# A change to a kernel

A Trainium2 kernel in raw Bass. Each change is traced through the code before it is run; then its result is given, and at the end why.

## The inputs

From the reference program:

~~~python
kernel_name = 'mk_prb_d1_jaxref_r8_b5fa3d'
~~~

The reference program's inputs, by name, type and shape:

~~~text
L0_attn_x: float32 [16, 256, 256]
L0_attn_gamma: float32 [256]
L0_attn_beta: float32 [256]
L0_attn_W1: float32 [128, 256]
L0_attn_b1: float32 [128]
L0_attn_W2: float32 [64, 128]
L0_attn_b2: float32 [64]
L0_attn_W3: float32 [1, 64]
L0_attn_b3: float32 [1]
L0_attn_Wqkv: float32 [192, 256]
L0_attn_bqkv: float32 [192]
L0_attn_Wout: float32 [256, 64]
L0_attn_bout: float32 [256]
L0_ffn_router: float32 [256, 8]
L0_ffn_w_up_gate: float32 [8, 256, 352]
L0_ffn_w_down: float32 [8, 176, 256]
L0_ffn_shared_w_up_gate: float32 [256, 1408]
L0_ffn_shared_w_down: float32 [704, 256]
~~~

## The kernel

This version passes the check below. Parts that the changes do not touch are left out, as marked.

~~~python
import concourse.bass as bass
from concourse import mybir
from contextlib import ExitStack
def lsn_attention_moe_block(
    nc: bass.Bass,
    x_d: bass.AP,
    gamma_d: bass.AP,
    beta_d: bass.AP,
    w1t_d: bass.AP,
    b1_d: bass.AP,
    w2t_d: bass.AP,
    b2_d: bass.AP,
    w3_d: bass.AP,
    b3_d: bass.AP,
    wqkvt_d: bass.AP,
    bqkv_d: bass.AP,
    woutt_d: bass.AP,
    bout_d: bass.AP,
    router_d: bass.AP,
    wug_d: bass.AP,
    wdn_d: bass.AP,
    swug_d: bass.AP,
    swdn_d: bass.AP,
    out_d: bass.AP,
):
# ... lines 26 to 28 left out
    ALU = mybir.AluOpType
    ACT = mybir.ActivationFunctionType
    AX = mybir.AxisListType.X
    ds = bass.ds
    P = 128
    NB, S, D = x_d.shape
    DC = D // P
    NT = NB * S // P
    HALVES = S // P
    F1, G2 = w2t_d.shape
    KD = woutt_d.shape[0]
    HEADS, HD = 32, KD // 32
    TOPK = max(1, int(S * 0.1))
    ROUNDS = (TOPK + 7) // 8
    EPS = 1e-5
    SCALE = float(HD) ** -0.5
    E = router_d.shape[1]
    TOKENS = NB * S
    CAP = -(-TOKENS * 2 * 5 // (E * 4))
    SLOTS = E * CAP
    I = wdn_d.shape[1]
    TAIL = 64
    IM = I - TAIL
    J = swdn_d.shape[0]
    JC = (J - TAIL) // P
    LOWEST = -3.0e38
    UNIT = 4
    STEP_ROWS = 2 * UNIT
    STEPS = P // STEP_ROWS
    BSTEPS = HALVES * STEPS
    R1 = 4
    R2 = 8
    L3_BEHIND = 4
    NPE = CAP // P
    GPE = NPE // 2
    GB = 2 * GPE
    CT = 4
    NCH = NT // CT
    BEHIND = 3
    XE = 4
    IDLE = 1200
    RING = 4
    AHEAD = 2
    x_t = x_d.rearrange("b (h p) d -> p (b h) d", p=P)
    out_t = out_d.rearrange("b (h p) d -> p (b h) d", p=P)
    kv_dram = nc.dram_tensor("kv_rows", (TOKENS, 2 * KD), f32, kind="Internal").ap()
    slot_dram = nc.dram_tensor("slot_inputs", (SLOTS, D), f32, kind="Internal").ap()
    xn_dram = nc.dram_tensor("xn_rows", (P, TOKENS // P, D), f32, kind="Internal").ap()
    yslot_dram = nc.dram_tensor("slot_outputs", (SLOTS, D), f32, kind="Internal").ap()
    ctx = ExitStack()
    with ctx:
        def sb(name, shape, dt=f32):
            return ctx.enter_context(nc.sbuf_tensor(name, shape, dt))
        def sem(name):
            return ctx.enter_context(nc.semaphore(name))
# ... lines 84 to 95 left out
        earlier = sb("earlier", [P, P])
# ... lines 97 to 102 left out
        ARENA = 39584
# ... lines 104 to 106 left out
        def halves(name, n, *dims):
            pair = []
            for half in ("high", "low"):
                pair.append(nc.alloc_sbuf_tensor_at(f"{name}_{half}", [P, *dims], f32r, offset=arena_at + 4 * taken[0]))
                part(n)
            return pair
        def under(n, *dims):
            taken[0] -= n
            return part(n, *dims)
        def part(n, *dims):
            at = taken[0]
            taken[0] = at + n
            assert taken[0] <= ARENA
            view = arena[:, at:at + n]
            if len(dims) == 1:
                return view.rearrange("p (a b) -> p a b", a=dims[0])
            if len(dims) == 2:
                return view.rearrange("p (a b c) -> p a b c", a=dims[0], b=dims[1])
            return view
        h_both = part(2 * TOKENS, 2)
        hneg, hb = (h_both[:, k:k + 1, :].rearrange("p o n -> p (o n)") for k in range(2))
        rows_base = taken[0]
        r1 = part(R1 * STEP_ROWS * S, R1, STEP_ROWS)
        taken[0] += 4096
        attn_base = taken[0]
        kvg = part(2 * TOPK * 2 * KD, 2, TOPK)
        prod_at = taken[0]
        prod = part(TOPK * KD).rearrange("p (h r d) -> p h r d", h=HEADS, r=TOPK)
        taken[0] = prod_at
        pv = part(TOPK * KD).rearrange("p (h r d) -> p h r d", h=HEADS, r=TOPK)
        pexp = part(TOPK * HEADS, HEADS)
        sums = arena[:, taken[0]:taken[0] + KD + HEADS]
        sc = part(TOPK * HEADS, HEADS)
        z1 = part(S)
        z_both = part(HALVES * S, HALVES)
# ... lines 142 to 144 left out
        KEPT = ARENA - NT * D
# ... lines 146 to 152 left out
        gidx = sb("gidx", [P, 2, ROUNDS * 8], u32)
        smax = sb("smax", [P, HEADS])
        srec = sb("srec", [P, HEADS])
        off_diag = sb("off_diag", [P, HALVES, S])
        taken[0] = rows_base + R1 * STEP_ROWS * S
        kvs = part(HALVES * 2 * KD, HALVES)
        zeros = part(SLOTS // P * D // NB)
# ... lines 160 to 175 left out
        FIRST_PUT = 9
        early_rows = []
        taken[0] = attn_base
        for i in range(FIRST_PUT):
            if i == TOPK * 2 * KD // (HALVES * D):
                taken[0] = prod_at
            early_rows.append(part(HALVES * D, HALVES))
        assert taken[0] <= prod_at + TOPK * (KD + 2 * HEADS)
        taken[0] = attn_base + TOPK * 2 * KD
        logits = part(NT * E, NT)
# ... lines 186 to 225 left out
        xnb = part(CT * D, CT)
        hTs_r = [halves(f"hTs{i}", 512, 512) for i in range(RING)]
        xT_r.append(halves("xT1", DC * 512, DC, 512))
        ys = [part(CT * 2 * D, CT, 2) for _ in range(2)]
        fin = [part(CT * D, CT) for _ in range(2)]
        assert taken[0] <= experts_end
        xstage = sb("xstage", [P, HALVES, D])
        istage = sb("istage", [P, HALVES * 2], u32)
        sgs = [xstage[:, :, :].rearrange("p h d -> p (h d)"), off_diag[:, :, :].rearrange("p h s -> p (h s)")]
        sge.append(xstage[:, :, :])
        ps = ctx.enter_context(nc.psum_tensor("ps", [P, 8, 512], f32))
        ps_t1 = ps[:, 0, :].rearrange("p (c s) -> p c s", c=DC)
        ps_t2 = ps[:, 1, :].rearrange("p (c s) -> p c s", c=DC)
        ps_h = ps[:, 2, 0:S]
        ps_qkv = ps[:, 3, :].rearrange("p (h n) -> p h n", h=HALVES)
        ps_logit = ps[:, 4, 0:HALVES * E].rearrange("p (h n) -> p h n", h=HALVES)
        ps_before = ps[:, 7, 0:NT * E].rearrange("p (t e) -> p t e", e=E)
        ps_count = ps[:, 7, NT * E:2 * NT * E].rearrange("p (t e) -> p t e", e=E)
        PS2 = 3
        def ps_l2(n):
            return ps[:, 2 * (n % PS2):2 * (n % PS2) + 2, :]
        ps_query = ps[:, 7, 0:KD]
        ps_smax = ps[:, 7, KD:KD + HEADS]
        ps_sim = ps[:, 6, :].rearrange("p (h n) -> p h n", h=HALVES)
        def ps_xt(g):
            bank = (7, 4)[g] if g < 2 else 6 + g % 2
            return ps[:, bank, :].rearrange("p (c n) -> p c n", c=DC)
        def ps_gate(g):
            return ps[0:IM, 2 * (g % 2), 0:256]
        def ps_up(g):
            return ps[0:IM, 2 * (g % 2) + 1, 0:256]
        def ps_tail(g):
            return ps[:, 2 * (g % 2), 256:512]
        def ps_down(g):
            return ps[:, 4 + g % 2, :].rearrange("p (n d) -> p n d", n=2)
        first_loaded = sem("first_loaded")
        late_loaded = sem("late_loaded")
        x_loaded = sem("x_loaded")
        made = sem("made")
        ln_step = [sem(f"ln{r + 1}_step") for r in range(2)]
        rstd_ready = [sem(f"rstd{r + 1}_ready") for r in range(2)]
        logits_ready = sem("logits_ready")
        logits_saved = sem("logits_saved")
        t1_ready = sem("t1_ready")
# ... lines 270 to 274 left out
        qkv_ready = sem("qkv_ready")
        qkv_saved = sem("qkv_saved")
        kv_stored = sem("kv_stored")
        staged = sem("staged")
        early_staged = [sem(f"early_staged{i}") for i in range(FIRST_PUT)]
        xT1_kept = sem("xT1_kept")
        slots_zeroed = sem("slots_zeroed")
        route_step = sem("route_step")
        hot_ready = sem("hot_ready")
        dlog_ready = sem("dlog_ready")
        exp_routed = sem("exp_routed")
        counts_ready = sem("counts_ready")
        route_done = sem("route_done")
        scattered = sem("scattered")
        rested = sem("rested")
        r1_dve = sem("r1_dve")
        r1_act = sem("r1_act")
        l2_done = sem("l2_done")
        r2_done = sem("r2_done")
        l3_done = sem("l3_done")
        last_copied = sem("last_copied")
        sim_taken = sem("sim_taken")
        topk_step = sem("topk_step")
        idx_ready = sem("idx_ready")
        gathered = [sem(f"gathered{h}") for h in range(HALVES)]
        attn_step = sem("attn_step")
        query_moved = sem("query_moved")
        exp_ready = sem("exp_ready")
        xe_loaded = [sem(f"xe_loaded{i}") for i in range(XE)]
        wug_loaded = [sem(f"wug_loaded{i}") for i in range(2)]
        wdn_loaded = [sem(f"wdn_loaded{i}") for i in range(2)]
        xn_spilled = sem("xn_spilled")
        we_high = [sem(f"we_high{i}") for i in range(2)]
        we_low = [sem(f"we_low{i}") for i in range(2)]
        xt_done = sem("xt_done")
        xt_high = sem("xt_high")
        xt_low = sem("xt_low")
        gu_done = sem("gu_done")
        silu_done = sem("silu_done")
        mul_done = sem("mul_done")
        h_high = sem("h_high")
        h_low = sem("h_low")
        down_done = sem("down_done")
# ... lines 318 to 337 left out
        resid_ready = sem("resid_ready")
        prep_step = sem("prep_step")
        out_ready = sem("out_ready")
        down_taken = sem("down_taken")
        out_stored = [sem(f"out_stored{i}") for i in range(2)]
        START = 1
        started = [*ln_step, logits_ready, logits_saved, t1_ready, t2_ready, xT1s_ready, xn2T_ready, h_saved, qkv_ready, qkv_saved, kv_stored,
                   xT1_kept]
        FIRST_CONSTS, LATE_CONSTS = 16 * (5 + 2 * DC), 16 * 7
        LN = [3 * HALVES + 2, 3 * HALVES + 1]
        TS = 3 * ROUNDS - 1
        SUBBED, PV_DONE = 4, 5
        AS = PV_DONE + 4
        MADE = 11 + HALVES
        ROWS_AHEAD = 2
        LAG = 3
        GATHER_AT = 9
        PREP = 2 * CT
        SM = JC + 1
        SLOTS_S = NCH * SM
        GROUPS = BSTEPS // 2
        COPY = 17
        def dve_rows(s):
            return (6, 7, 6, 3, 3, 7, 5, 4, 5, 2, 7, 6, 2, 2, 3, 6)[s % STEPS]
        def h_rows(b, k):
            h = h_both[:, k:k + 1, b * S:(b + 1) * S] if b < NB - 1 else h_last[:, k:k + 1, :]
            return h.rearrange("p o n -> p (o n)")
        passed = {name: sem(f"{name}_passed") for name in ("dve", "pe", "pool")}
        def wait_alone(eng, name, what, value):
            eng.wait_ge(what, value)
            eng.sem_inc(passed[name], 1)
        UG_HIGH = {GPE * e - 3: e for e in range(1, E)}
        UG_LOW = {GPE * e - 2: e for e in range(1, E)}
        DN_HIGH = {GPE * e: e for e in range(1, E)}
        DN_LOW = {GPE * e + 1: e for e in range(1, E)}
        ALL = GB * (E // 2)
        EXP_AT = 0
        SWUG_HIGH, SWUG_LOW = {29: 0, 31: 1}, {32: 0, 34: 1}
        SWDN_HIGH, SWDN_LOW = 34, 37
        EXP_GROUP = {5: NT - 4, 25: NT - 3}
        TOKENS_HIGH, TOKENS_LOW = 36, 38
        EXP_SLOT = {10: NT - 2, 33: NT - 1}
        def expert_gate_up(i):
            return [(wug[i], *(h[:, :, :] for h in wug_r[i]))]
        def expert_down(i):
            return [(wdn[i][rows, m, :], *(h[rows, m, :] for h in wdn_r[i])) for m, rows in enumerate((slice(0, IM), slice(TAIL, 2 * TAIL)))]
        def expert_activations(g):
            return [(rows, sge[g % 3][rows, m, :], *(h[rows, m, :] for h in hTe_r[g % BEHIND]))
                    for m, rows in enumerate((slice(0, IM), slice(TAIL, 2 * TAIL)))]
        def slot_rows(m):
            return slice(0, P) if m < JC else slice(KD, KD + TAIL)
        def ps_heads():
            return ps[0:KD, 3, :]
        def ps_out(n, tiles=1):
            return ps[:, 4 + n:4 + n + tiles, 0:D]
        block = ctx.enter_context(nc.Block())
        @block.sync
        def _(sp):
            def load_x(b):
                sp.dma_start(xn1[:, ds(b * HALVES, HALVES), :], x_t[:, ds(b * HALVES, HALVES), :]).then_inc(x_loaded, 16)
            def load_const(dst, src, done):
                sp.dma_start(dst, src).then_inc(done, 16)
# ... lines 400 to 423 left out
            LOADS = 4
# ... lines 425 to 428 left out
            def store_batch(b):
                sp.dma_start(zv[:, ds(b, 1), :].rearrange("p k n -> p (k n)"), zeros).then_inc(slots_zeroed, 16)
                sp.wait_ge(ln_step[0], START + (b + 1) * LN[0])
                sp.dma_start(xn_dram[:, ds(b * HALVES, HALVES), :], xn1[:, ds(b * HALVES, HALVES), :]).then_inc(xn_spilled, 16)
                sp.wait_ge(qkv_saved, START + b * 2 + 2)
                sp.dma_start(kv_dram[ds(b * S, S), :].rearrange("(h p) n -> p h n", p=P), kvs)\
                  .then_inc(kv_stored, 16)
# ... lines 436 to 439 left out
            with sp.Fori(NB - LOADS, NB) as b:
                store_batch(b)
            sp.wait_ge(route_done, 1)
            sp.wait_ge(xn_spilled, 16 * NB)
            for i in range(FIRST_PUT):
                sp.dma_start(early_rows[i], xn_dram[:, i * HALVES:(i + 1) * HALVES, :]).then_inc(early_staged[i], 16)
            def stage(i):
                sp.dma_start(xstage[:, 0, :], xn_dram[:, ds(i + FIRST_PUT * HALVES, 1), :].rearrange("p o d -> p (o d)")).then_inc(staged, 16)
                sp.dma_start(istage[:, 0:2], slot_put[:, ds((i + FIRST_PUT * HALVES) * 2, 2)]).then_inc(staged, 16)
# ... lines 449 to 452 left out
            sp.wait_ge(last_copied, 1)
            sp.wait_ge(r1_dve, (NB - 1) * BSTEPS)
            sp.wait_ge(r1_act, (NB - 1) * BSTEPS)
            def expert_rows(dram, g):
                return dram[ds(g // GPE * CAP, CAP), :].rearrange("(p n) d -> p n d", p=P)[:, 2 * (g % GPE):2 * (g % GPE) + 2, :]
            def load_gate_up(e):
                sp.dma_start(wug[e % 2], wug_d[ds(e, 1), :, :].rearrange("o (c p) m -> p (o c) m", p=P)).then_inc(wug_loaded[e % 2], 16)
            def load_down(e):
                raw = wdn[e % 2]
                sp.dma_start(raw[0:IM, 0, :], wdn_d[ds(e, 1), 0:IM, :].rearrange("o p d -> p (o d)"))\
                  .then_inc(wdn_loaded[e % 2], 16)
                sp.dma_start(raw[TAIL:2 * TAIL, 1, :], wdn_d[ds(e, 1), IM:I, :].rearrange("o p d -> p (o d)"))\
                  .then_inc(wdn_loaded[e % 2], 16)
            def load_slots(g):
                sp.dma_start(xe[g % XE], expert_rows(slot_dram, g)).then_inc(xe_loaded[g % XE], 16)
            def store_group(g):
                sp.wait_ge(down_copied, g + 1)
                sp.dma_start(expert_rows(yslot_dram, g), oute[g % 2]).then_inc(y_stored[g % 2], 16)
# ... lines 471 to 476 left out
            SPLIT = 4
            SWUG_LOAD = 5
            SWDN_LOAD = SWUG_LOAD + 2 * DC * SPLIT
            WIDTH = 2 * J // SPLIT
            def load_shared_gate_up(c, j):
                sp.dma_start(swug[:, c, j * WIDTH:(j + 1) * WIDTH], swug_d[c * P:(c + 1) * P, j * WIDTH:(j + 1) * WIDTH])\
                  .then_inc(swug_loaded, 16)
            def load_shared_down(m):
                if m < JC:
                    sp.dma_start(swdn[:, m, :], swdn_d[m * P:(m + 1) * P, :]).then_inc(swdn_loaded, 16)
                else:
                    sp.dma_start(swdn[0:KD, JC, :], woutt_d).then_inc(swdn_loaded, 16)
                    sp.dma_start(swdn[KD:KD + TAIL, JC, :], swdn_d[JC * P:J, :]).then_inc(swdn_loaded, 16)
# ... lines 490 to 507 left out
            def load_resid(c):
                if c:
                    sp.wait_ge(resid_ready, 2 * c - 1)
                sp.dma_start(resid, x_t[:, c * CT:(c + 1) * CT, :]).then_inc(resid_loaded, 16)
                sp.dma_start(xnb, xn_dram[:, c * CT:(c + 1) * CT, :]).then_inc(resid_loaded, 16)
            def store_output(c, b):
                if c < NCH - 1:
                    sp.wait_ge(prep_step, c * PREP + (b + 1) * CT)
                else:
                    sp.wait_ge(out_ready, b + 1)
                sp.dma_start(out_t[:, c * CT + 2 * b:c * CT + 2 * b + 2, :], fin[c % 2][:, 2 * b:2 * b + 2, :]).then_inc(out_stored[c % 2], 16)
# ... lines 519 to 530 left out
        def _(pool):
# ... lines 532 to 550 left out
            def inverse_root(b, r):
                pool.wait_ge(ln_step[r], START + b * LN[r] + (2 * HALVES + 1))
                nc.gpsimd.tensor_tensor(rstd[:, r, :], veps[:, r, :], neg_half, ALU.pow).then_inc(rstd_ready[r], 1)
# ... lines 554 to 560 left out
            def pace(b, op):
                if op % EVERY == 0:
                    wait_alone(pool, "pool", l2_done, b * BSTEPS + (BSTEPS + GATHER_AT + op * BSTEPS // ROW))
            def rest(count):
                nc.gpsimd.memset(idle_cols, 0.0).then_inc(rested, 1)
                wait_alone(pool, "pool", rested, count)
            def put(rows, slots):
                pool.indirect_dma_start(out=slot_dram, out_offset=bass.IndirectOffsetOnAxis(ap=slots, axis=0), in_=rows, in_offset=None,
                                        bounds_check=SLOTS - 1, oob_is_err=False).then_inc(scattered, 16)
            def scatter_early(i):
                wait_alone(pool, "pool", early_staged[i], 16)
                for h in range(HALVES):
                    for k in range(2):
                        n = (i * HALVES + h) * 2 + k
                        put(early_rows[i][:, h, :], slot_put[:, n:n + 1])
                    rest(i * HALVES + h + 1)
            def scatter_tile(b):
                wait_alone(pool, "pool", staged, b * 32 + 32)
                for k in range(2):
                    pace(b, TOPK + k)
                    put(xstage[:, 0, :], istage[:, k:k + 1])
            held = {}
            def hold(what, count):
                if count > held.get(what.name, 0):
                    held[what.name] = count
                    wait_alone(pool, "pool", what, count)
            def gather_turn(t, r):
                if t == NT - 4:
                    return l2_done, NB * BSTEPS - BSTEPS + GATHER_AT + r * (BSTEPS - GATHER_AT) // TOPK
                if t == NT - 1 and r >= IN_GROUPS:
                    return sgu_done, 1 + (r - IN_GROUPS) // 2
                return gu_done, GATHER_GROUP[t] + r * 5 // 8
# ... lines 593 to 605 left out
            def split_expert(parts, loaded, count, done):
                pool.wait_ge(loaded, count)
                for i, (raw, high, low) in enumerate(parts):
                    nc.gpsimd.tensor_copy(high, raw).then_inc(we_high[0], 1)
                    wait_alone(pool, "pool", we_high[0], done + (i + 1))
                    nc.gpsimd.tensor_tensor(low, raw, high.bitcast(f32), ALU.subtract).then_inc(we_low[0], 1)
                    wait_alone(pool, "pool", we_low[0], done + (i + 1))
            def zero_pads():
                pool.wait_ge(l2_done, NB * BSTEPS)
                for high, low in (*wdn_r, *hTe_r):
                    nc.gpsimd.memset(high[0:TAIL, 1, :].bitcast(f32), 0.0).then_inc(pads_zeroed, 1)
                    nc.gpsimd.memset(low[0:TAIL, 1, :].bitcast(f32), 0.0).then_inc(pads_zeroed, 1)
            def add_residual(c):
                pool.wait_ge(resid_loaded, (c + 1) * 32)
                if c == 0:
                    pool.wait_ge(down_done, ALL)
                if c >= 2:
                    pool.wait_ge(out_stored[c % 2], c // 2 * 32)
                if 2 <= c < NCH - 1:
                    hold(sgu_done, c * SM + 4)
                nc.gpsimd.tensor_tensor(fin[c % 2], resid, xnb, ALU.add).then_inc(resid_ready, 1)
                pool.wait_ge(resid_ready, 2 * c + 1)
                nc.gpsimd.tensor_tensor(fin[c % 2], fin[c % 2], bout[:, :].unsqueeze(1).to_broadcast([P, CT, D]), ALU.add)\
                    .then_inc(resid_ready, 1)
            GATHER_GROUP = {NT - 3: 0, NT - 2: 16, NT - 1: 32}
            IN_GROUPS = 13
            EVERY = 1
            ROW = HALVES * TOPK + 2
# ... lines 634 to 653 left out
            def output_turn(c, i):
                if c == 0:
                    return 4 + i * 3 // 4
                return (10, 15, 20, 25, 30, 36, 42)[c - 1] + i * 5 // 8
# ... lines 658 to 676 left out
        def _(pe):
            pe.wait_ge(made, MADE)
            def transpose_first(b):
                pe.wait_ge(ln_step[0], START + b * LN[0] + (LN[0] - 1))
                pe.wait_ge(xT1_kept, START + b)
                for h in range(HALVES):
                    for c in range(DC):
                        last = nc.tensor.transpose(ps_t1[:, c, h * P:(h + 1) * P], xn1s[:, h, c * P:(c + 1) * P], ident[:, :])
                last.then_inc(t1_ready, 1)
            def router_logits(b):
                pe.wait_ge(xT1s_ready, START + b + 1)
                pe.wait_ge(logits_saved, START + b)
                for h in range(HALVES):
                    for c in range(DC):
                        last = nc.tensor.matmul(ps_logit[:, h, :], xT1s[:, c, h * P:(h + 1) * P], router[:, c, :],
                                                start=(c == 0), stop=(c == DC - 1))
                last.then_inc(logits_ready, 1)
            def transpose_second(b):
                pe.wait_ge(ln_step[1], START + b * LN[1] + LN[1])
                pe.wait_ge(xn2T_ready, START + b * DC)
                for h in range(HALVES):
                    for c in range(DC):
                        last = nc.tensor.transpose(ps_t2[:, c, h * P:(h + 1) * P], xn2s[:, h, c * P:(c + 1) * P], ident[:, :])
                last.then_inc(t2_ready, 1)
            def project(b):
                pe.wait_ge(xn2T_ready, START + b * DC + DC)
                pe.wait_ge(h_saved, START + b * 2)
                for c in range(DC):
                    last = nc.tensor.matmul(ps_h, w1t[:, c, :], xn2T[:, c, :], start=(c == 0), stop=(c == DC - 1))
                last.then_inc(h_ready, 1)
                pe.wait_ge(qkv_saved, START + b * 2)
                for h in range(HALVES):
                    for c in range(DC):
                        last = nc.tensor.matmul(ps_qkv[:, h, 0:3 * KD], xn2T[:, c, h * P:(h + 1) * P], wqkvt[:, c, :],
                                                start=(c == 0), stop=(c == DC - 1))
                last.then_inc(qkv_ready, 1)
# ... lines 713 to 724 left out
            def count_choices():
                pe.wait_ge(hot_ready, 1)
                hv = hots.rearrange("p t e -> p (t e)")
                nc.tensor.matmul(ps[:, 7, 0:NT * E], earlier[:, :], hv, start=True, stop=True)
                nc.tensor.matmul(ps[:, 7, NT * E:2 * NT * E], ones[:, :], hv, start=True, stop=True).then_inc(counts_ready, 1)
            def layer2(n):
                pe.wait_ge(r1_dve, n + 1)
                pe.wait_ge(r1_act, n + 1)
                if n >= PS2:
                    pe.wait_ge(r2_done, n - PS2 + 1)
                for u in range(2):
                    for v in range(2):
                        last = nc.tensor.matmul(ps_l2(n)[v * G2:(v + 1) * G2, u, :], w2t[:, :],
                                                r1[:, n % R1, 4 * u + 2 * v:4 * u + 2 * v + 2, :], start=True, stop=True)
                last.then_inc(l2_done, 1)
            def layer3(b, q):
                pe.wait_ge(r2_done, b * BSTEPS + 2 * q + 2)
                if q == 0 and b:
                    pe.wait_ge(sim_taken, b)
                at = 32 - 2 * q
                for c in range(4):
                    last = nc.tensor.matmul(ps[32 * c:32 * c + 32, 6, :], w3win[:, at:at + 32],
                                            r2[:, (2 * q + c // 2) % R2, 512 * (c % 2):512 * (c % 2) + 512],
                                            start=(q == 0), stop=(q == GROUPS - 1))
                if q == GROUPS - 1:
                    last.then_inc(l3_done, 1)
            for n in range(NB * BSTEPS):
                b, s = divmod(n, BSTEPS)
                if n == 1:
                    pe.wait_ge(h_saved, START + 2 * NB)
                    pe.wait_ge(qkv_saved, START + 2 * NB)
                layer2(n)
                if n == 10:
                    count_choices()
                if n == STEPS:
                    pe.wait_ge(route_done, 1)
                if s == L3_BEHIND + 1:
                    layer3(b, 0)
                elif s % 2 == 0 and s > L3_BEHIND:
                    layer3(b, (s - L3_BEHIND) // 2)
                elif s % 2 == 0 and s < L3_BEHIND and b:
                    layer3(b - 1, GROUPS + (s - L3_BEHIND) // 2)
            def products(to, weights, moving, first, last_one):
                for i, (a, b) in enumerate(((0, 0), (0, 1), (1, 0))):
                    mm = nc.tensor.matmul(to, weights[a], moving[b], start=(first and i == 0), stop=(last_one and i == 2))
                return mm
            def transpose_slots(g):
                if g == 0:
                    pe.wait_ge(attn_step, (NT - 5) * AS + SUBBED)
                if g == 1:
                    pe.wait_ge(r2_done, NB * BSTEPS - 2)
                if g == 2:
                    pe.wait_ge(sim_taken, NB)
                if g >= 3:
                    pe.wait_ge(xt_low, g - 1)
                pe.wait_ge(xe_loaded[g % XE], (g // XE + 1) * 16)
                for n in range(2):
                    for c in range(DC):
                        last = nc.tensor.transpose(ps_xt(g)[:, c, n * P:(n + 1) * P],
                                                   xe[g % XE][:, n, c * P:(c + 1) * P], ident[:, :])
                last.then_inc(xt_done, 1)
            def gate_up(g):
                i = g // GPE
                if g % GPE == 0:
                    pe.wait_ge(we_low[i % 2], i // 2 * 3 + 1)
                pe.wait_ge(xt_low, g + 1)
                if g >= 2:
                    pe.wait_ge(mul_done, g - 1)
                for to, col, w in ((ps_gate(g), 0, IM), (ps_up(g), IM, IM), (ps_tail(g), 2 * IM, 2 * TAIL)):
                    for c in range(DC):
                        last = products(to, [h[:, c, col:col + w] for h in wug_r[i % 2]], [h[:, c, :] for h in xTe_r[g % (AHEAD + 1)]],
                                        c == 0, c == DC - 1)
                last.then_inc(gu_done, 1)
# ... lines 798 to 821 left out
            def transpose_heads(c):
                for n in range(CT):
                    last = nc.tensor.transpose(ps_heads()[:, n * P:(n + 1) * P], qao[:, c * CT + n, :], ident[:, :])
                last.then_inc(aoT_done, 1)
            def shared_gate_up(q):
# ... lines 827 to 831 left out
                if q < 2:
                    pe.wait_ge(mul_done, ALL - 1 + q)
                else:
                    pe.wait_ge(smul_done, q - 1)
                if c and m == 1:
                    pe.wait_ge(aoT_low, c)
                if m == JC:
                    transpose_heads(c)
                for bank, at in ((2 * (q % 2), m * P), (2 * (q % 2) + 1, (JC + m) * P)) if m < JC else ((2, 2 * JC * P),):
                    for k in range(DC):
                        last = products(ps[:, bank, :], [w[:, k, at:at + P] for w in swug_r], [x[:, k, :] for x in xT_r[c % 2]],
                                        k == 0, k == DC - 1)
                last.then_inc(sgu_done, 1)
# ... lines 845 to 868 left out
        def step_rows(s):
            return [P * (k % 2) + 32 * (2 * (s % 2) + k // UNIT) + 2 * (s // 2) + k // 2 % 2 for k in range(STEP_ROWS)]
        @block.scalar
        def _(act):
            act.wait_ge(made, 5)
            nc.scalar.activation(smax[:, 0:1], ones[:, 0:1], ACT.Copy)
            def keep_first(b):
                act.wait_ge(ln_step[0], START + b * LN[0] + (LN[0] - 1))
                nc.scalar.activation(xn1[:, ds(b * HALVES, HALVES), :], xn1s, ACT.Copy).then_inc(ln_step[0], 1)
                act.wait_ge(t1_ready, START + b + 1)
                act.wait_ge(logits_ready, START + b)
                nc.scalar.activation(xT1s, ps_t1, ACT.Copy).then_inc(xT1s_ready, 1)
                nc.scalar.activation(xT1[:, :, ds(b * S, S)], ps_t1, ACT.Copy).then_inc(xT1_kept, 1)
            def relu1(b, s):
                n = b * BSTEPS + s
                if n >= R1:
                    act.wait_ge(l2_done, n - R1 + 1)
                if n == 0:
                    act.wait_ge(h_saved, START + 2)
                if b == NB - 1 and s == 0:
                    act.wait_ge(last_copied, 1)
                for k in range(dve_rows(s), STEP_ROWS):
                    at = step_rows(s)[k]
                    last = nc.scalar.activation(r1[:, n % R1, k, :], h_rows(b, 0), ACT.Relu, bias=h_rows(b, 1)[:, at:at + 1])
                last.then_inc(r1_act, 1)
            def keep_second(b, ahead=0):
                act.wait_ge(t2_ready, START + b + 1)
                act.wait_ge(qkv_ready, START + b)
                for c in range(DC):
                    nc.scalar.activation(xn2T[:, c, :], ps_t2[:, c, :], ACT.Identity, scale=gamma[:, c:c + 1],
                                         bias=beta[:, c:c + 1]).then_inc(xn2T_ready, 1)
                for s in range(ahead):
                    relu1(0, s)
                act.wait_ge(h_ready, b + 1)
                nc.scalar.activation(hneg[:, ds(b * S, S)], ps_h, ACT.Copy, scale=-1.0).then_inc(h_saved, 1)
                nc.scalar.activation(hb[:, ds(b * S, S)], ps_h, ACT.Identity, bias=b1[:, 0:1]).then_inc(h_saved, 1)
            keep_first(0)
            act.wait_ge(first_loaded, FIRST_CONSTS)
            with act.Fori(0, NB - 1) as b:
                keep_first(b + 1)
                keep_second(b)
            keep_second(NB - 1, ROWS_AHEAD)
            act.wait_ge(late_loaded, LATE_CONSTS)
            act.wait_ge(qkv_ready, START + NB)
            act.wait_ge(h_saved, START + 2 * NB)
            act.wait_ge(xT1_kept, START + NB)
            def relu2(n):
                act.wait_ge(l2_done, n + 1)
                if n == 0:
                    act.wait_ge(slots_zeroed, 16 * NB)
                    act.wait_ge(kv_stored, START + 16 * NB)
                    act.wait_ge(xn_spilled, 16 * NB)
                nc.scalar.activation(r2[:, n % R2, :].rearrange("p (u n) -> p u n", u=2), ps_l2(n), ACT.Relu, bias=b2[:, 0:1]).then_inc(r2_done, 1)
            def exp_scores(t):
                act.wait_ge(attn_step, t * AS + SUBBED)
                nc.scalar.activation(pexp, sc, ACT.Exp, scale=SCALE).then_inc(exp_ready, 1)
            for b in range(NB):
                for s in range(BSTEPS):
                    n = b * BSTEPS + s
                    if n >= ROWS_AHEAD:
                        relu1(b, s)
                    if n == 9:
                        act.wait_ge(dlog_ready, 1)
                        nc.scalar.activation(edlog, dlog, ACT.Exp).then_inc(exp_routed, 1)
                    if n >= LAG:
                        relu2(n - LAG)
                    if s % STEPS == EXP_AT and b > 1:
                        exp_scores(b * HALVES + (s // STEPS - 4))
            for back in range(LAG, 0, -1):
                relu2(NB * BSTEPS - back)
            def gate_up_high(e):
                act.wait_ge(wug_loaded[e % 2], (e // 2 + 1) * 16)
                for raw, high, low in expert_gate_up(e % 2):
                    nc.scalar.activation(high, raw, ACT.Copy).then_inc(we_high[e % 2], 1)
            def down_high(e):
                act.wait_ge(wdn_loaded[e % 2], (e // 2 + 1) * 32)
                for raw, high, low in expert_down(e % 2):
                    nc.scalar.activation(high, raw, ACT.Copy).then_inc(we_high[e % 2], 1)
            def shared_gate_up_high(c):
                act.wait_ge(swug_loaded, 128)
                nc.scalar.activation(swug_r[0][:, c, :], swug[:, c, :], ACT.Copy).then_inc(shared_high, 1)
            def shared_down_high():
                act.wait_ge(swdn_loaded, 16 * (JC + 2))
                nc.scalar.activation(swdn_r[0][:, :, :], swdn, ACT.Copy).then_inc(shared_high, 1)
            def tokens_high(c):
                if c >= 2:
                    act.wait_ge(sgu_done, (c - 1) * SM)
                if c == 1:
                    act.wait_ge(down_done, ALL)
                nc.scalar.activation(xT_r[c % 2][0][:, :, :], xT1[:, :, c * (CT * P):(c + 1) * (CT * P)], ACT.Copy).then_inc(xT_high, 1)
            def slots_high(g):
                act.wait_ge(xt_done, g + 1)
                if g == 0:
                    act.wait_ge(l2_done, NB * BSTEPS)
                if g > AHEAD:
                    act.wait_ge(gu_done, g - AHEAD)
                nc.scalar.activation(xTe_r[g % (AHEAD + 1)][0][:, :, :], ps_xt(g), ACT.Copy).then_inc(xt_high, 1)
            def copy_down(g):
                act.wait_ge(down_done, g + 1)
                if g >= 2:
                    act.wait_ge(y_stored[g % 2], g // 2 * 16)
                nc.scalar.activation(oute[g % 2], ps_down(g), ACT.Copy).then_inc(down_copied, 1)
            def gate_silu(g):
                act.wait_ge(gu_done, g + 1)
                if g >= 3:
                    act.wait_ge(h_low, g - 2)
                nc.scalar.activation(sge[g % 3][0:IM, 0, :], ps_gate(g), ACT.Silu)
                nc.scalar.activation(sge[g % 3][TAIL:2 * TAIL, 1, :], ps_tail(g)[0:TAIL], ACT.Silu).then_inc(silu_done, 1)
            def activations_high(g):
                act.wait_ge(mul_done, g + 1)
                for rows, h, high, low in expert_activations(g):
                    last = nc.scalar.activation(high, h, ACT.Copy)
                last.then_inc(h_high, 1)
            for g in range(AHEAD):
# ... lines 983 to 1003 left out
            def slot_silu(q):
                m = q % SM
                rows = slot_rows(m)
                act.wait_ge(sgu_done, q + 1)
                if q == 0:
                    act.wait_ge(h_low, ALL - 1)
                if q >= 2:
                    act.wait_ge(slow_done, q - 1)
                nc.scalar.activation(sgs[q % 2][rows], ps[:, 2 * (q % 2), :] if m < JC else ps[0:TAIL, 2, :], ACT.Silu).then_inc(ssilu_done, 1)
            def slot_high(q):
                rows = slot_rows(q % SM)
                act.wait_ge(smul_done, q + 1)
                nc.scalar.activation(hTs_r[q % RING][0][rows, :], sgs[q % 2][rows], ACT.Copy).then_inc(shigh_done, 1)
            def heads_high(c):
                act.wait_ge(aoT_done, c + 1)
                nc.scalar.activation(hTs_r[(c * SM + JC) % RING][0][0:KD, :], ps_heads(), ACT.Copy).then_inc(aoT_high, 1)
            for q in range(SLOTS_S):
                c, m = divmod(q, SM)
                slot_silu(q)
                if q:
                    slot_high(q - 1)
                else:
                    activations_high(ALL - 1)
                if m == JC:
# ... lines 1028 to 1036 left out
        def _(dve):
            def tokens(b, h):
                return xn1[:, ds(b * HALVES + h, 1), :].rearrange("p o d -> p (o d)")
# ... lines 1040 to 1053 left out
            def normalize(b, r):
                dve.wait_ge(rstd_ready[r], b + 1)
                dve.wait_ge(t2_ready if r else t1_ready, START + b)
                for h in range(HALVES):
                    nc.vector.tensor_scalar((xn2s if r else xn1s)[:, h, :], tokens(b, h), mv[:, r, h, 0:1],
                                            rstd[:, r, h:h + 1], ALU.subtract, ALU.mult).then_inc(ln_step[r], 1)
            def save_logits(b):
                dve.wait_ge(logits_ready, START + b + 1)
                nc.vector.tensor_copy(logits[:, ds(b * HALVES, HALVES), :], ps_logit).then_inc(logits_saved, 1)
            def save_projections(b):
                dve.wait_ge(qkv_ready, START + b + 1)
                nc.vector.tensor_tensor(qao[:, ds(b * HALVES, HALVES), :], ps_qkv[:, :, 0:KD],
                                        bqkv[:, 0:KD].unsqueeze(1).to_broadcast([P, HALVES, KD]), ALU.add).then_inc(qkv_saved, 1)
                dve.wait_ge(kv_stored, START + b * 16)
                nc.vector.tensor_tensor(kvs, ps_qkv[:, :, KD:3 * KD],
                                        bqkv[:, KD:3 * KD].unsqueeze(1).to_broadcast([P, HALVES, 2 * KD]), ALU.add)\
                    .then_inc(qkv_saved, 1)
            def copy_last():
                nc.vector.tensor_copy(h_last, h_both[:, :, (NB - 1) * S:NB * S]).then_inc(last_copied, 1)
            def relu1_begin(n):
                if n >= R1:
                    dve.wait_ge(l2_done, n - R1 + 1)
            def relu1_row(b, s, k):
                at = step_rows(s)[k]
                row = nc.vector.tensor_scalar(r1[:, (b * BSTEPS + s) % R1, k, :], h_rows(b, 0), h_rows(b, 1)[:, at:at + 1], 0.0, ALU.add, ALU.max)
                if k == dve_rows(s) - 1:
                    row.then_inc(r1_dve, 1)
            def rows_ahead():
                dve.wait_ge(h_saved, START + 2)
                for s in range(ROWS_AHEAD):
                    for k in range(dve_rows(s)):
                        relu1_row(0, s, k)
# ... lines 1086 to 1088 left out
            def both_layernorms(b):
                dve.wait_ge(x_loaded, b * 16 + 32)
                statistics((b + 1, 0), (b, 1))
                normalize(b + 1, 0)
                normalize(b, 1)
                save_logits(b)
# ... lines 1095 to 1106 left out
            def link(ins):
                steps[0] += 1
                ins.then_inc(route_step, 1)
                dve.wait_ge(route_step, steps[0])
            ROUTED = NT // 4
            def route(s):
# ... lines 1113 to 1148 left out
                if s == 15:
# ... lines 1150 to 1155 left out
                    link(nc.vector.tensor_tensor(route_w[:, :, :], route_w[:, :, :], valid, ALU.mult))
                    dve.sem_inc(route_done, 1)
            dve.wait_ge(made, MADE)
            dve.wait_ge(late_loaded, LATE_CONSTS)
# ... lines 1160 to 1163 left out
            def zs(h):
                return [z_late if h else z0, z1, z0, z1]
            def take_sims(b):
                dve.wait_ge(l3_done, b + 1)
                nc.vector.scalar_tensor_tensor(z_both, ps_sim, b3[:, 0:1], off_diag[:, :, :], ALU.add, ALU.mult).then_inc(sim_taken, 1)
            def topk_max(t, h, r, b):
                if r == 0:
                    wait_alone(dve, "dve", sim_taken, b + 1)
                else:
                    wait_alone(dve, "dve", topk_step, t * TS + 3 * r)
                nc.vector.max(top8[:, r, :], zs(h)[r]).then_inc(topk_step, 1)
            def topk_find(t, h, r):
                wait_alone(dve, "dve", topk_step, t * TS + (3 * r + 1))
                if r < ROUNDS - 1:
                    nc.vector.match_replace(zs(h)[r + 1], top8[:, r, :], zs(h)[r], LOWEST).then_inc(topk_step, 1)
                nc.vector.max_index(idx8[:, r, :], top8[:, r, :], zs(h)[r]).then_inc(topk_step, 1)
            def topk_rows(t, h, b):
                dve.wait_ge(topk_step, t * TS + TS)
                nc.vector.tensor_scalar(gidx[:, h, :], idx8[:, :, :].rearrange("p r k -> p (r k)"), batch_row[:, ds(b, 1)], None, ALU.add)\
                    .then_inc(idx_ready, 1)
            def query(t):
                return ps_query if t < NT - 4 else qao[:, t, :]
            def move_query(t):
                nc.vector.tensor_copy(ps_query, qao[:, t, :]).then_inc(query_moved, 1)
            def head_max(t):
                return ps_smax if t < NT - 4 else smax[:, :]
            def weigh(t, h, n, first=False):
                if not first:
                    dve.wait_ge(attn_step, t * AS)
                if t < NT - 4:
                    dve.wait_ge(query_moved, t + 1)
                dve.wait_ge(gathered[h], n * (16 * TOPK))
                nc.vector.tensor_tensor(prod.rearrange("p h r d -> p r h d"),
                                        kvg[:, h, :, 0:KD].rearrange("p r (h d) -> p r h d", d=2),
                                        query(t).unsqueeze(1).to_broadcast([P, TOPK, KD]).rearrange("p r (h d) -> p r h d", d=2), ALU.mult)\
                    .then_inc(attn_step, 1)
            def add_pairs(t):
                dve.wait_ge(attn_step, t * AS + 1)
                nc.vector.tensor_tensor(sc, prod[:, :, :, 0], prod[:, :, :, 1], ALU.add).then_inc(attn_step, 1)
            def find_max(t):
                dve.wait_ge(attn_step, t * AS + 2)
                nc.vector.tensor_reduce(head_max(t), sc, AX, ALU.max).then_inc(attn_step, 1)
            def less_max(t):
                dve.wait_ge(attn_step, t * AS + 3)
                nc.vector.tensor_tensor(sc, sc, head_max(t).unsqueeze(2).to_broadcast([P, HEADS, TOPK]), ALU.subtract)\
                    .then_inc(attn_step, 1)
            def times_values(t, h):
                dve.wait_ge(exp_ready, t + 1)
                nc.vector.tensor_tensor(pv.rearrange("p h r d -> p r h d"),
                                        kvg[:, h, :, KD:2 * KD].rearrange("p r (h d) -> p r h d", d=2),
                                        pexp.rearrange("p h r -> p r h").unsqueeze(3).to_broadcast([P, TOPK, HEADS, 2]), ALU.mult)\
                    .then_inc(attn_step, 1)
            def sum_values(t):
                dve.wait_ge(attn_step, t * AS + PV_DONE)
                nc.vector.tensor_reduce(sums[:, 0:KD].rearrange("p (h d) -> p h d", d=2), pv.rearrange("p h r d -> p h d r"), AX, ALU.add)\
                    .then_inc(attn_step, 1)
            def sum_weights(t):
                dve.wait_ge(exp_ready, t + 1)
                nc.vector.tensor_reduce(sums[:, KD:KD + HEADS], pexp, AX, ALU.add).then_inc(attn_step, 1)
            def invert(t):
                dve.wait_ge(attn_step, t * AS + (AS - 2))
                nc.vector.reciprocal(srec[:, :], sums[:, KD:KD + HEADS]).then_inc(attn_step, 1)
            def scale(t):
                dve.wait_ge(attn_step, t * AS + (AS - 1))
                nc.vector.tensor_tensor(qao[:, ds(t, 1), :].rearrange("p o (h d) -> p (o h) d", d=2),
                                        sums[:, 0:KD].rearrange("p (h d) -> p h d", d=2),
                                        srec[:, :].unsqueeze(2).to_broadcast([P, HEADS, 2]), ALU.mult).then_inc(attn_step, 1)
            TAKE, TOP = 5, 6
            def pair_batch(b, done):
# ... lines 1233 to 1286 left out
            def split_low(parts, high_done, done, low_done):
                for i, (raw, high, low) in enumerate(parts):
                    dve.wait_ge(high_done, done + (i + 1))
                    nc.vector.tensor_tensor(low, raw, high.bitcast(f32), ALU.subtract).then_inc(low_done, 1)
            def tokens_low(c):
                dve.wait_ge(xT_high, c + 1)
                high, low = xT_r[c % 2]
                nc.vector.tensor_tensor(low[:, :, :], xT1[:, :, c * (CT * P):(c + 1) * (CT * P)], high[:, :, :].bitcast(f32), ALU.subtract)\
                    .then_inc(xT_low, 1)
            def slots_low(g):
                dve.wait_ge(xt_high, g + 1)
                x = xTe_r[g % (AHEAD + 1)]
                nc.vector.tensor_tensor(x[1][:, :, :], ps_xt(g), x[0][:, :, :].bitcast(f32), ALU.subtract).then_inc(xt_low, 1)
            def gate_times_up(g):
                dve.wait_ge(silu_done, g + 1)
                for (rows, h, high, low), up in zip(expert_activations(g), (ps_up(g), ps_tail(g)[TAIL:2 * TAIL])):
                    last = nc.vector.tensor_tensor(h, h, up, ALU.mult)
                last.then_inc(mul_done, 1)
            def activations_low(g):
                dve.wait_ge(h_high, g + 1)
                for rows, h, high, low in expert_activations(g):
                    last = nc.vector.tensor_tensor(low, h, high.bitcast(f32), ALU.subtract)
                last.then_inc(h_low, 1)
            def last_topk(t, *rounds):
                for r in rounds:
                    topk_max(t, t % 2, r, NB - 1)
                    topk_find(t, t % 2, r)
                    if r == ROUNDS - 1:
                        topk_rows(t, t % 2, NB - 1)
            TOPK_AT = {5: (NT - 2, 0), 12: (NT - 2, 1), 14: (NT - 2, 2), 15: (NT - 2, 3), 17: (NT - 1, 0), 25: (NT - 1, 1), 30: (NT - 1, 2, 3)}
            ATTENTION_AT = {g: (t, i) for t, groups in ((NT - 4, (0, 1, 2, 4, 9, 10, 12, 14)), (NT - 3, (19, 20, 22, 24, 27, 29, 35, 39)))
                            for i, g in enumerate(groups)}
            ATTENTION_SLOT = {q: (t, i) for t, slots in ((NT - 2, (0, 1, 6, 7, 12, 13, 18, 19)), (NT - 1, (24, 25, 30, 31, 36, 37, 42, 43)))
                              for i, q in enumerate(slots)}
            WEIGH_SLOT = {(NCH - 1) * SM + 3: (NCH - 2, (0, 1)), (NCH - 1) * SM + 4: (NCH - 2, (2, 3)), (NCH - 1) * SM + JC: (NCH - 1, (0, 1))}
# ... lines 1322 to 1369 left out
            def slot_times_up(q):
                m = q % SM
                rows, bank = slot_rows(m), 2 * (q % 2) + 1 if m < JC else 2
                dve.wait_ge(ssilu_done, q + 1)
                nc.vector.tensor_tensor(sgs[q % 2][rows], sgs[q % 2][rows], ps[rows, bank, :], ALU.mult).then_inc(smul_done, 1)
            def slot_low(q):
                rows = slot_rows(q % SM)
                high, low = hTs_r[q % RING]
                dve.wait_ge(shigh_done, q + 1)
                nc.vector.tensor_tensor(low[rows, :], sgs[q % 2][rows], high[rows, :].bitcast(f32), ALU.subtract).then_inc(slow_done, 1)
            def heads_low(c):
                high, low = hTs_r[(c * SM + JC) % RING]
                dve.wait_ge(aoT_high, c + 1)
                nc.vector.tensor_tensor(low[0:KD, :], ps_heads(), high[0:KD, :].bitcast(f32), ALU.subtract).then_inc(aoT_low, 1)
            def weigh_output(c, n):
                if n == 0 and c == NCH - 1:
                    dve.wait_ge(resid_ready, 2 * c + 2)
                if n % 2 == 0:
                    dve.wait_ge(ys_gathered[c % 2][n // 2], (c // 2 + 1) * (16 * CT))
                    if c < NCH - 1:
                        dve.wait_ge(down_taken, 2 * c + (n // 2 + 1))
                for k in range(2):
                    if k:
                        dve.wait_ge(prep_step, c * PREP + (2 * n + 1))
                    nc.vector.scalar_tensor_tensor(fin[c % 2][:, n, :], ys[c % 2][:, n, k, :], route_w[:, c * CT + n, k:k + 1],
                                                   fin[c % 2][:, n, :], ALU.mult, ALU.add).then_inc(prep_step, 1)
            def add_down(c, b, done):
                dve.wait_ge(sdown_done, 2 * c + (b + 1))
                nc.vector.tensor_tensor(fin[c % 2][:, 2 * b:2 * b + 2, :], ps_out(2 * b, 2), fin[c % 2][:, 2 * b:2 * b + 2, :], ALU.add)\
                    .then_inc(done, 1)
# ... lines 1400 to 1426 left out
_PRE = "L0_attn_"
_INS = [("L0_attn_x", False), ("L0_attn_gamma", False), ("L0_attn_beta", False), ("L0_attn_W1", True), ("L0_attn_b1", False),
# ... lines 1429 to 1432 left out
_OUTS = [((16, 256, 256), "float32")]
def kernel(**inputs):
# ... lines 1435 to 1440 left out
    for name, transposed in _INS:
# ... lines 1442 to 1450 left out
        args.append(nc.dram_tensor(f"in_{name}_dram", a.shape, _mybir.dt.from_np(a.dtype), kind="ExternalInput").ap())
    for i, (shape, dtype) in enumerate(_OUTS):
        dt = _mybir.dt.from_np(_np.dtype(dtype))
        args.append(nc.dram_tensor(f"out_{i}_dram", shape, dt, kind="ExternalOutput").ap())
# ... lines 1455 to 1459 left out
~~~

## The check

Each version is built for the chip and then run in the instruction-level simulator with its race detector on. The run must end, and the outputs must be finite and agree with the reference within bounds. A version can fail by a data race, a semaphore race, a deadlock, NaN or inf, wrong values, a read of memory that it has not written, or a refusal by the build. The simulator fills memory that was never written with NaN and refuses most reads of bytes that still belong to an earlier tile. The race detector takes semaphore waits and drains, with what follows from them, as order. Queue order serves between TensorE's matmuls and transposes, except in the row-tile case below; on another engine it does not order a compute instruction's write after an earlier compute instruction's read, whatever the distance. It also counts as data races, when nothing orders them, two engines on one PSUM bank and 32-partition quadrant, reads included; two matmuls from different row tiles of one tiling mode into one bank and quadrant; and two Pool instructions in which different Q7 cores both read or both write the same 16 partitions, the cores being counted from each operand's start partition. A wait on an engine's compute instruction covers its earlier compute instructions. Most reads of SBUF or PSUM bytes last written under another tensor's name are refused, padding included.

## Change 1, to the kernel above

~~~diff
--- before.py
+++ after.py
@@ -244,8 +244,9 @@
         PS2 = 3
         def ps_l2(n):
             return ps[:, 2 * (n % PS2):2 * (n % PS2) + 2, :]
-        ps_query = ps[:, 7, 0:KD]
-        ps_smax = ps[:, 7, KD:KD + HEADS]
+        ps_hneg = ps[:, 7, 0:S]
+        ps_query = ps[:, 7, S:S + KD]
+        ps_smax = ps[:, 7, S + KD:S + KD + HEADS]
         ps_sim = ps[:, 6, :].rearrange("p (h n) -> p h n", h=HALVES)
         def ps_xt(g):
             bank = (7, 4)[g] if g < 2 else 6 + g % 2
@@ -293,6 +294,7 @@
         r2_done = sem("r2_done")
         l3_done = sem("l3_done")
         last_copied = sem("last_copied")
+        batch_moved = sem("batch_moved")
         sim_taken = sem("sim_taken")
         topk_step = sem("topk_step")
         idx_ready = sem("idx_ready")
@@ -356,9 +358,9 @@
         SM = JC + 1
         SLOTS_S = NCH * SM
         GROUPS = BSTEPS // 2
-        COPY = 17
+        COPY, MOVE = 17, 18
         def dve_rows(s):
-            return (6, 7, 6, 3, 3, 7, 5, 4, 5, 2, 7, 6, 2, 2, 3, 6)[s % STEPS]
+            return (7, 7, 7, 2, 3, 7, 5, 5, 5, 5, 5, 6, 2, 3, 4, 5)[s % STEPS]
         def h_rows(b, k):
             h = h_both[:, k:k + 1, b * S:(b + 1) * S] if b < NB - 1 else h_last[:, k:k + 1, :]
             return h.rearrange("p o n -> p (o n)")
@@ -771,6 +773,7 @@
             def transpose_slots(g):
                 if g == 0:
                     pe.wait_ge(attn_step, (NT - 5) * AS + SUBBED)
+                    pe.wait_ge(r1_act, NB * BSTEPS)
                 if g == 1:
                     pe.wait_ge(r2_done, NB * BSTEPS - 2)
                 if g == 2:
@@ -887,9 +890,13 @@
                     act.wait_ge(h_saved, START + 2)
                 if b == NB - 1 and s == 0:
                     act.wait_ge(last_copied, 1)
+                from_psum = s > (0 if b else MOVE)
+                if from_psum:
+                    act.wait_ge(batch_moved, b + 1)
                 for k in range(dve_rows(s), STEP_ROWS):
                     at = step_rows(s)[k]
-                    last = nc.scalar.activation(r1[:, n % R1, k, :], h_rows(b, 0), ACT.Relu, bias=h_rows(b, 1)[:, at:at + 1])
+                    last = nc.scalar.activation(r1[:, n % R1, k, :], ps_hneg if from_psum else h_rows(b, 0), ACT.Relu,
+                                                bias=h_rows(b, 1)[:, at:at + 1])
                 last.then_inc(r1_act, 1)
             def keep_second(b, ahead=0):
                 act.wait_ge(t2_ready, START + b + 1)
@@ -912,6 +919,12 @@
             act.wait_ge(qkv_ready, START + NB)
             act.wait_ge(h_saved, START + 2 * NB)
             act.wait_ge(xT1_kept, START + NB)
+            def move_batch(b):
+                if b == 0:
+                    act.wait_ge(route_done, 1)
+                else:
+                    act.wait_ge(r1_act, b * BSTEPS)
+                nc.scalar.activation(ps_hneg, h_rows(b, 0), ACT.Copy).then_inc(batch_moved, 1)
             def relu2(n):
                 act.wait_ge(l2_done, n + 1)
                 if n == 0:
@@ -927,6 +940,8 @@
                     n = b * BSTEPS + s
                     if n >= ROWS_AHEAD:
                         relu1(b, s)
+                    if s == (0 if b else MOVE):
+                        move_batch(b)
                     if n == 9:
                         act.wait_ge(dlog_ready, 1)
                         nc.scalar.activation(edlog, dlog, ACT.Exp).then_inc(exp_routed, 1)
~~~

### Trace

1. The diff, hunk by hunk.
- `ps_hneg = ps[:, 7, 0:S]` is new in PSUM bank 7; `ps_query` and `ps_smax` shift up by S columns in that bank.
- A new semaphore, `batch_moved`.
- A constant `MOVE = 18` is added and the `dve_rows` table altered.
- `transpose_slots(0)` gains `pe.wait_ge(r1_act, NB * BSTEPS)`, ahead of its writes to bank 7.
- ScalarE's `relu1` reads `ps_hneg` instead of SBUF for s > 18 in batch 0 and s > 0 in later batches, after a wait on `batch_moved`.
- `move_batch` is a ScalarE copy from `h_rows(b, 0)` into `ps_hneg`.
- The main ScalarE loop calls `move_batch` at s = 18 (b = 0) or s = 0.

2. Shapes of bank 7. The output is (16, 256, 256), so NB = 16, S = 256, D = 256, NT = 32, HALVES = 2, STEPS = 16, BSTEPS = 32. HEADS = 32 and the pair views use d = 2, so KD = 64. Columns are 0:256 for `ps_hneg`, 256:320 for `ps_query` and 320:352 for `ps_smax`, all under 512. The columns are disjoint, but all three sit in bank 7 on all four quadrants.

3. The row table. Entries run from 2 to 7, so each step has both DVE rows and at least one ScalarE row out of 8; `last` is always bound and `row.then_inc(r1_dve, 1)` fires once. `step_rows` covers k = 0..7 regardless of the split. That is consistent.

4. Legality of the new operands. ScalarE reads and writes PSUM, and the tensor is f32; the Trainium skill's PSUM page asks a 4-byte dtype for such a write. `ps_hneg` is [128, 256], matching `h_rows(b, 0)` and `r1[:, n % R1, k, :]`. The bias stays in SBUF. Legal.

5. Does `move_batch(0)` deadlock? At n = 18, ScalarE has issued `relu1(0, 18)`, then waits for `route_done`. Route needs `exp_routed` (ScalarE at n = 9) and `counts_ready` (`count_choices` on PE at n == 10); both come earlier. PE itself waits for `route_done` at n == STEPS = 16. The body of `route` is partly left out, but its printed end `dve.sem_inc(route_done, 1)` follows a `link`, which waits for the last route op. No cycle appears, and the DVE reads of `ps_before` and `ps_count` in route are ordered before the first `ps_hneg` write.

6. Is `ps_hneg` written before it is read? In batch 0, s = 19 waits `batch_moved >= 1`; the copy was issued at s = 18. In batch 1, s = 0 gives `from_psum` False and reads SBUF, then `move_batch(1)` waits `r1_act >= 32`, covering all `ps_hneg` reads of batch 0; s = 1 waits `batch_moved >= 2`. In b = 15, `relu1` at s = 0 has already waited `last_copied`, so `h_last` is written before the copy. On ScalarE's own accesses the chain closes, including the overwrite.

7. PE's side of bank 7. `count_choices` writes it at PE step 10, before `route_done`. `transpose_slots(0)` writes it with `ps_xt(0)`, and the added wait `r1_act >= 512` covers ScalarE's last `ps_hneg` read. `layer2` uses banks 0 to 5 and `layer3` bank 6. No PE conflict remains there.

8. Does the Vector engine use bank 7 while ScalarE does? `query(t)` returns `ps_query` for t < 28, and `head_max(t)` returns `ps_smax`. The DVE lines are `nc.vector.tensor_copy(ps_query, qao[:, t, :])`, the multiply in `weigh`, the reduce into `head_max(t)` in `find_max`, and the subtract in `less_max`. Before the change only DVE touched the bank in this phase. The Trainium skill's PSUM page states that VectorE and ScalarE on one bank and quadrant collide even with disjoint columns, and reads against reads too. The question becomes whether semaphores keep the two apart.

9. When these DVE ops run. The callers are in `pair_batch`, partly left out, but the semaphores pin a window. `exp_scores(t)` on ScalarE is called for b > 1 with t = 2b + (s // 16 - 4): b = 2, s = 0 gives t = 0, s = 16 gives t = 1. It waits `attn_step >= t * AS + SUBBED`, with SUBBED = 4, so `weigh(1)` through `less_max(1)` end before ScalarE passes (2, 16). `weigh(1)` itself waits `attn_step >= 9`, hence after `scale(0)`, hence after `times_values(0)`, which waits `exp_ready >= 1` from ScalarE at (2, 0). So those four DVE ops fall between ScalarE's `exp_scores(0)` at (2, 0) and `exp_scores(1)` at (2, 16).

10. What ScalarE does in that window: `relu1(2, 1)` to `relu1(2, 16)`, the last issued before `exp_scores(1)` in its loop body. Each has s > 0, so each reads bank 7, up to six times per step.

11. Could the step semaphores separate them? `relu1` on ScalarE at step n waits `l2_done >= n - 3`, which holds once DVE's rows up to step n - 4 are done. Through that chain ScalarE may be up to four steps past DVE's last signalled step. In the other direction `relu1_begin` gives DVE the same slack. A DVE `weigh` placed after the rows of step n is therefore unordered with ScalarE's rows at nearby steps such as n + 1. `batch_moved` is waited only by ScalarE in the printed lines, and the diff adds no DVE wait.

12. Could an unseen DVE wait close it? The hunks add nothing to `pair_batch`. The old code had no need to hold DVE clear of ScalarE's rows, which read SBUF, and exclusion would also require ScalarE to wait for each attention op; its printed `relu1` waits are only `l2_done`, `h_saved`, `last_copied` and `batch_moved`. For instance, `relu1(2, 16)` precedes the `attn_step` wait, so nothing holds its reads back until `less_max(1)` ends. The finding stands: an unordered DVE and ScalarE access on bank 7, all quadrants.

13. The copy itself. `move_batch(b)` for b ≥ 2 waits only on `r1_act`, so its write to bank 7 also lacks order with DVE's `ps_query` and `ps_smax` accesses near batch starts. It is a second instance of the same fault.

14. Weighing. Write-before-read, legality and the waits for route and transposes hold. Bank 7 is now shared by two engines through most of batches 1 to 15, with no order between `less_max` or `weigh` and `relu1`. The race detector counts such pairs even with disjoint columns. The forecast is a data race by PSUM bank conflict, ahead of any wrong value.

Verdict before the run: it fails with a data race (chance of passing: 4 in 100).

### Result

The version failed with a data race.

~~~text
PsumBankConflict: PSUM bank conflict (core 0): DVE WRITE(ps) and the earlier Activation READ(ps) both use PSUM bank 7, partitions 0-31, and nothing orders them: the earlier instruction is Activation instruction #346 and engine DVE is only synchronized with Activation instructions through #332.
Prior Instruction I-10479 : ACT Activation out=[dt.float32@arena_set+11776:[[39584, 128], [1, 256]]] in=[dt.float32@ps_set+3584:[[4096, 128], [1, 256]], dt.float32@arena_set+4473:[[39584, 128], [1, 1]], 1, 0] func=ActivationFunctionType.Relu 
Current Instruction I-15371 : DVE TensorCopy out=[dt.float32@ps_set+3840:[[4096, 128], [1, 64]]] in=[dt.float32@qao_set:[[2048, 128], [1, 64]]]  update:S[query_moved]++1
~~~

## Trying a fix

Step 12 found this fault. ACT I-10479 reads `ps_hneg` at 3584 = 7*512; DVE I-15371, the `move_query` copy named in step 8, writes `ps_query` at 3840. DVE is synchronized only through #332, not #346. Both DVE operands must leave bank 7; `xstage[:, 1, :]` seems free until the experts.

~~~diff
--- before.py
+++ after.py
@@ -246,6 +246,6 @@
             return ps[:, 2 * (n % PS2):2 * (n % PS2) + 2, :]
         ps_hneg = ps[:, 7, 0:S]
-        ps_query = ps[:, 7, S:S + KD]
-        ps_smax = ps[:, 7, S + KD:S + KD + HEADS]
+        ps_query = xstage[:, 1, 0:KD]
+        ps_smax = xstage[:, 1, KD:KD + HEADS]
         ps_sim = ps[:, 6, :].rearrange("p (h n) -> p h n", h=HALVES)
         def ps_xt(g):
~~~

The attention operands keep their instructions, shapes and semaphores but use SBUF, so ScalarE alone holds bank 7 between `route_done` and `transpose_slots(0)`. No space is added: 96 of 256 columns are used. The staging DMAs touch only half 0, and SiLU writes to `xstage` follow PE's wait on `attn_step` for tile 27. The risks are a left-out use of half 1 or of bank 7; neither looks likely. Chance of passing: 86 in 100.

The patched version passed the check.

The run confirms that nothing collides in bank 7 and that half 1 of `xstage` was free, which the try had guessed over left-out lines; it was not run on a chip. The patch cures the fault, adds no wait and keeps ScalarE's PSUM reads. It gives up the PSUM places of query and head maximum. "Both DVE operands must leave bank 7" is too strong: semaphores ordering both engines' accesses would also do. Moving `ps_smax` was not tested alone.

## Why change 1 failed

The rule is in the check and on the Trainium skill's PSUM page: two engines on one bank and quadrant collide even at disjoint columns, with `PSUM_COLLISION` and mostly wrong data for the reader. `move_query` also stands in the passing kernel; what protected it was that ScalarE did not touch that bank in this phase. On a chip the change would do harm whenever the accesses overlap in time (not run).

The trace in hindsight. Steps 8 to 12 decided it: disjoint columns do not help, and no printed wait separates DVE from the nearby steps of `relu1`. They follow batch 2; the message meets the fault earlier, in batch 1, since its bias column 4473 - 4096 = 377 is batch 1, row 121. It comes through `move_query`, whose copy step 8 had listed.

Step 14 is false where it says "with no order between `less_max` or `weigh` and `relu1`". Some order exists: `exp_scores(1)` at (2, 16) waits `attn_step >= 13`, so `less_max(1)` precedes `relu1(2, 17)`. Only nearby pairs are unordered.

Step 12 inferred that the partly left-out `pair_batch` holds no closing wait; the result settles that for the reported pair. Step 5 rested on partly left-out `route`. Step 13's second instance, the write by `move_batch`, is not in the message; the patched version keeps that write and removes the DVE accesses it would meet.

To carry over. When a change makes one engine access a PSUM bank that another engine already uses, check that semaphore waits or drains order every pair of their accesses to the same quadrant of that bank, reads included and whichever engine comes first; disjoint columns do not separate them.
